# A change to a kernel

A Trainium2 kernel in Tile. Each change is traced through the code before it is run; then its result is given, and at the end why.

## The inputs

The reference program's inputs, by name, type and shape:

~~~text
L0_attn_x: float32 [16, 256, 256]
L0_attn_wq: float32 [256, 256]
L0_attn_wk: float32 [64, 256]
L0_attn_wv: float32 [64, 256]
L0_attn_wo: float32 [256, 256]
L0_ffn_Wr: float32 [8, 256]
L0_ffn_Wg: float32 [8, 256, 128]
L0_ffn_Wu: float32 [8, 256, 128]
L0_ffn_Wd: float32 [8, 128, 256]
L0_ffn_Wg_s: float32 [256, 128]
L0_ffn_Wu_s: float32 [256, 128]
L0_ffn_Wd_s: float32 [128, 256]
L1_attn_qkv_w: float32 [3072, 256]
L1_attn_g_w: float32 [2048, 256]
L1_attn_b_w: float32 [16, 256]
L1_attn_gk_w: float32 [16, 256]
L1_attn_conv_w: float32 [3072, 4]
L1_attn_out_norm_w: float32 [128]
L1_attn_o_w: float32 [256, 2048]
L1_ffn_lut: float32 [16]
L1_ffn_gate_idx: int32 [688, 256]
L1_ffn_up_idx: int32 [688, 256]
L1_ffn_down_idx: int32 [256, 688]
~~~

## The kernel

This version passes the check below. Parts that the changes do not touch are left out, as marked.

~~~python
from contextlib import ExitStack
from itertools import cycle
import numpy as np
import concourse.bass as bass
import concourse.tile as tile
from concourse import mybir
from concourse._compat import with_exitstack
F32 = mybir.dt.float32
I32 = mybir.dt.int32
U8 = mybir.dt.uint8
F16 = mybir.dt.float16
BF16 = mybir.dt.bfloat16
F32R = mybir.dt.float32r
AF = mybir.ActivationFunctionType
ALU = mybir.AluOpType
AX = mybir.AxisListType
PSUM = bass.MemoryType.PSUM
DRAM = bass.MemoryType.DRAM
P = 128
B, S, D = 16, 256, 256
NT = B * S // P
NSB = NT // 4
EPS = 1e-5
# ... lines 24 to 27 left out
G = H1 // KV1
LEVELS = (2, 4, 8, 16, 32)
XS = 2.0**12
SMALL = 2.0**-40
WS, NS, OS, HS = 2.0**13, 2.0**10, 20.0, 0.5
PS0_BUFS = {"s": 3, "m": 3, "e": 1, "y": 1}
PS0_ROLE = {"s": "s", "t": "s", "p": "m", "n": "s", "v": "m", "o": "m", "r": "s", "e": "e", "y": "y", "l": "m", "g": "m"}
PS_BUFS = {"pr": 2, "fr": 3, "bk": 3}
INTER1, NLUT = 688, 16
LOOKED_UP = (("gidx", INTER1, D), ("uidx", INTER1, D), ("didx", D, INTER1))
NF = (INTER1 + P - 1) // P
def bcast(ap, axis, n):
    shape = list(ap.shape)
    shape.insert(axis, n)
    return ap.unsqueeze(axis).to_broadcast(shape)
def weave(*parts):
    turns = sorted((lo + (hi - lo) * (k + 0.5) / n, at, g) for at, (g, n, lo, hi) in enumerate((*x, 0, 1)[:4] if len(x) == 2 else x for x in parts) if g is not None for k in range(n))
    for _, _, g in turns:
        next(g, None)
@with_exitstack
def kernel_body(ctx: ExitStack, tc: tile.TileContext, a, out):
    nc = tc.nc
    PE, ACT, DVE, POOL = nc.tensor, nc.scalar, nc.vector, nc.gpsimd
    persist = ctx.enter_context(tc.tile_pool(name="persist", bufs=1))
    dram = ctx.enter_context(tc.tile_pool(name="scratch", bufs=1, space=DRAM))
    psum = None
    ident = persist.tile([P, P], F32, tag="ident", name="ident")
    nc.sync.dma_start(out=ident, in_=a["ident"])
    x = persist.tile([P, NT, D], F32, tag="x", name="x")
    def load_x(tiles):
        nc.sync.dma_start(
            out=x[:, tiles.start : tiles.stop, :],
            in_=a["x"][P * tiles.start : P * tiles.stop, :].rearrange("(n p) d -> p n d", p=P),
        )
    load_x(slice(0, 2))
    neghalf = persist.tile([P, 16], F32, tag="neghalf", name="neghalf")
    POOL.memset(neghalf, -0.5)
    def rsqrt_(t, n):
        POOL.tensor_tensor(t, t, neghalf[:, :n], ALU.pow)
    identh = persist.tile([P, P], F16, tag="identh", name="identh")
    DVE.tensor_copy(identh, ident)
    def normed(pool, name, tiles, xn, scale):
        n = len(tiles)
        st = pool.tile([P, 4, 6], F32, tag="ln_st", name=f"st_{name}", bufs=2)
        mv = pool.tile([P, 4, 2], F32, tag="ln_mv", name=f"mv_{name}", bufs=2)
        rs, shift = (pool.tile([P, 4], F32, tag=f"ln_{k}", name=f"{k}_{name}", bufs=2)[:, :n] for k in ("rs", "shift"))
# ... lines 74 to 81 left out
        for i, t in enumerate(tiles):
            ACT.activation(xn[i], x[:, t, :], AF.Identity, bias=shift[:, i : i + 1], scale=rs[:, i : i + 1])
    def halve(pair, src):
        ACT.copy(pair[0], src)
        DVE.tensor_tensor(pair[1], src, pair[0].bitcast(F32) if pair[0].dtype == F32R else pair[0], ALU.subtract)
    def three(ps, l, r):
        todo = [(c, m, n) for c in range(2) for m, n in ((0, 0), (0, 1), (1, 0))]
        for k, (c, m, n) in enumerate(todo):
            PE.matmul(ps, lhsT=l[m][:, c], rhs=r[n][:, c], start=k == 0, stop=k == len(todo) - 1)
    def normed_pair(pool, tiles, tag, bufs, bank, dt=F32R, scale=1, at="ln_xn"):
        n, nm = len(tiles), f"{tag}_{tiles[0]}"
        xn = pool.tile([P, n, D], F32, tag=at, name=f"xn_{nm}", bufs=1 if at == "ln_xn" else 2)
        normed(pool, nm, tiles, [xn[:, i] for i in range(n)], scale)
        pair = [pool.tile([P, 2, n * P], dt, tag=f"{tag}{m}", name=f"{tag}{m}_{nm}", bufs=bufs) for m in range(2)]
# ... lines 96 to 103 left out
    ones = persist.tile([P, P], F32, tag="ones", name="ones")
    POOL.memset(ones, 1.0)
    def greatest_of(p, bank, ts, name, sizes=()):
        n = len(ts)
        m = p.tile([P, n], F32, tag="mx", name=f"mx_{name}", bufs=2)
        for k, parts in enumerate(ts):
            mk = p.tile([P, len(parts)], F32, tag=f"mk{k}", name=f"mk_{name}_{k}", bufs=2)
# ... lines 111 to 119 left out
        mt = p.tile([n, 1], F32, tag="mt", name=f"mt_{name}", bufs=2)
        DVE.tensor_reduce(mt, pm[:n, :P], AX.X, ALU.max)
        diag = p.tile([n, n], F32, tag="diag", name=f"diag_{name}", bufs=2)
# ... lines 123 to 125 left out
        out = p.tile([P, n], F32, tag="most", name=f"most_{name}", bufs=2)
        DVE.tensor_scalar(out, pb[:, :n], 1e-12, None, ALU.max)
        return out
    def scales(p, most, name, bufs=2):
        n = most.shape[-1]
        up, down = (p.tile([P, n], F32, tag=f"{k}_{name[:2]}", name=f"{k}_{name}", bufs=bufs) for k in ("up", "down"))
        DVE.reciprocal(up, most)
        DVE.tensor_scalar(up, up, WS, None, ALU.mult)
        DVE.tensor_scalar(down, most, 1.0 / (WS * NS), None, ALU.mult)
        return up, down
    def split(pair, t, scale):
        ACT.activation(pair[0], t, AF.Copy, scale=scale)
        DVE.scalar_tensor_tensor(pair[1], t, scale, pair[0], ALU.mult, ALU.subtract)
    def ahead(stage, loads):
        left = [stage(*l) for l in loads[:1]]
        def take(use):
            left.extend(stage(*l) for l in loads[len(left) : len(left) + 1])
            take.at += 1
            return left[take.at - 1]
        take.at = 0
        return take
    def now(g):
        while True:
            try:
                next(g)
            except StopIteration as e:
                return e.value
    wl = {k: dram.tile([2, D, NF * P] if rows > D else [2, NF * P, D], F16, tag=f"wl_{k}", name=f"wl_{k}") for k, rows, cols in LOOKED_UP}
    lut_up, lut_down, gated_up, lut_y = (persist.tile([P, 1], F32, tag=n, name=n) for n in ("lut_up", "lut_down", "gated_up", "lut_y"))
    def lookups(pool, bank):
        R, L = P // NLUT, 688
        def small(n, shape, dt=F32):
            return pool.tile([P] + shape, dt, tag=f"lk_{n}", name=f"lk_{n}", bufs=1)
        lut, value, entry = small("lut", [1]), small("value", [1]), small("entry", [R])
        most, parts = lut_down, small("parts", [2, R], F16)
        all_ = pool.tile([P, L], F32, tag="lk_w", name="lk_all", bufs=1)[:, :NLUT]
# ... lines 162 to 175 left out
        zero = pool.tile([P, L], I32, tag="lk_w", name="lk_zero", bufs=1).bitcast(F16)
# ... lines 177 to 185 left out
        for name in wl:
            flat[name] = dram.tile([P, 2 * L], BF16, tag=f"ix_{name}", name=f"ix_{name}")
            src = a[name].rearrange("(p m) -> p m", p=P)
            for at in range(0, 2 * L, L):
                ix = pool.tile([P, L], I32, tag="lk_w", name=f"ix_{name}_{at}", bufs=1)
                xb = pool.tile([P, L], BF16, tag="lk_o", name=f"xb_{name}_{at}")
# ... lines 192 to 195 left out
        for name, rows, cols in LOOKED_UP:
            n = rows // R
            for c in range(0, cols, P):
                m = min(P, cols - c)
                src = flat[name].rearrange("p m -> (p m)")[c * rows : (c + m) * rows].rearrange("(r m) -> r m", r=R)
                w = pool.tile([P, 2, L], F16, tag="lk_w", name=f"lk_w_{name}_{c}", bufs=1)[:m, :, :rows]
                by_row = w.rearrange("p h (r n) -> p h r n", r=R)
                step = L // m
                for k0 in range(0, n, step):
                    ks = min(step, n - k0)
                    xb = pool.tile([P, L], BF16, tag="lk_x", name=f"xr_{name}_{c}_{k0}")[:, : ks * m]
                    nc.sync.dma_start(out=xb, in_=bcast(src[:, k0 * m : (k0 + ks) * m], 0, NLUT))
                    hot = pool.tile([P, L], F16, tag="lk_o", name=f"hot_{name}_{c}_{k0}")[:, : ks * m]
# ... lines 209 to 215 left out
    conv = persist.tile([P, 24, 4], F32, tag="conv", name="conv")
    onw, onw_size, most_conv = (persist.tile([P, 1], F32, tag=n, name=n) for n in ("onw", "onw_size", "most_conv"))
    beta = persist.tile([P, NT, H1], F32, tag="beta", name="beta")
    xd = [[dram.tile([P, 2, 512], F16, tag=f"xd{s}_{n}", name=f"xd{s}_{n}") for n in range(2)] for s in range(NSB)]
    al_d, dc_d = (dram.tile([NT, H1, P], F32, tag=n, name=n) for n in ("al_d", "dc_d"))
    ws = {}
    halves = lambda k, cols=slice(None): [a[k][c * P : (c + 1) * P, cols] for c in range(2)]
    def weights(j, p, one, stage, early=False):
        home = persist if j % 2 == 0 else p
        tile = lambda name, shape, dt=F32: home.tile([P] + shape, dt, tag=name, name=f"{name}_{j}", bufs=1)
# ... lines 226 to 268 left out
    def gates(p, one):
# ... lines 270 to 272 left out
        st = p.tile([P, 2, 2 * H1], F32, tag="bgk", name="st_bgk", bufs=1)
# ... lines 274 to 277 left out
        bgk = [p.tile([P, 2, 2 * H1], F16, tag=f"bgk{n}", name=f"bgk{n}", bufs=1) for n in range(2)]
        split(bgk, st, up[:, 0:1])
        def of(bs):
# ... lines 281 to 290 left out
            parts = p.tile([P, 512], F32, tag="e32", name=f"ga_{nm}", bufs=3)[:, : 8 * h].rearrange("p (k i n) -> p k i n", k=4, i=n)
# ... lines 292 to 303 left out
            gd = p.tile([P, 4 * H1], F32, tag="gd", name=f"gd_{nm}", bufs=1)[:, :h]
# ... lines 305 to 308 left out
            al, dc = p.tile([P, 512], F32, tag="e32", name=f"al_{nm}", bufs=3)[:h, : 2 * P].rearrange("p (n t) -> n p t", n=2)
# ... lines 310 to 316 left out
    def layer0(l0):
        wpool = l0.enter_context(tc.tile_pool(name="w0", bufs=1))
        p = l0.enter_context(tc.tile_pool(name="a", bufs=2))
        def bank(name, tag, dt=F32):
            return psum.tile([P, 512 if dt == F32 else 1024], dt, tag=PS0_ROLE[tag], name=name, bufs=PS0_BUFS[PS0_ROLE[tag]])
        def load(name, shape, src, queue=nc.scalar):
            t = wpool.tile(list(shape), F32, tag=name, name=f"w_{name}")
            queue.dma_start(out=t, in_=src)
            return t
        def load_pair(name, shape, srcs):
            pair = [wpool.tile([P] + list(shape), F32R, tag=f"{name}{m}", name=f"w_{name}{m}") for m in range(2)]
            for n, (at, src) in enumerate(srcs):
                hi, lo = (at(t) for t in pair)
                st = p.tile([P, 512], F32, tag="e32", name=f"st_{name}_{n}", bufs=3)
                st = st[:, : hi.shape[1] * hi.shape[2]].rearrange("p (c n) -> p c n", c=hi.shape[1])
                nc.sync.dma_start(out=st, in_=src)
                halve((hi, lo), st)
            return pair
# ... lines 335 to 339 left out
        for n in ("cmask", "cmaskT"):
            st = p.tile([P, P], F32, tag="t1", name=f"st_{n}", bufs=1)
            nc.sync.dma_start(out=st, in_=a[n])
            mb.append(wpool.tile([P, P], BF16, tag=n, name=f"w_{n}"))
            DVE.tensor_copy(mb[-1], st)
        identb = wpool.tile([P, P], BF16, tag="identb", name="identb")
        DVE.tensor_copy(identb, ident)
        Qt, Kt, V, qd, kd = [], [], [], [], []
        zero, one_ = (p.tile([P, S], BF16, tag=f"h{n}", name=k) for n, k in enumerate(("zero", "one")))
        POOL.memset(zero, 0.0)
        POOL.memset(one_, 1.0)
        for n in range(3):
            Qt.append(wpool.tile([P, 4, 4, 2, P], BF16, tag=f"Qt{n}", name=f"Qt{n}"))
            Kt.append(wpool.tile([P, 2, 4, S], BF16, tag=f"Kt{n}", name=f"Kt{n}"))
# ... lines 354 to 358 left out
            qd.append(dram.tile([51, 2, 16 * S], BF16, tag=f"qd{n}", name=f"qd{n}"))
            kd.append(dram.tile([6, 8, 2, 2, 4 * S], BF16, tag=f"kd{n}", name=f"kd{n}"))
            nc.sync.dma_start(out=qd[n][48:].rearrange("n f (h t) -> (n f h) t", t=S), in_=zero[:96])
        for n in range(4):
            V.append(wpool.tile([P, 2, KV0, 25], BF16, tag=f"V{n}", name=f"V{n}"))
            POOL.memset(V[n][:, :, :, 0:1], 1.0)
        def prepare(b):
# ... lines 366 to 369 left out
            t1 = p.tile([P, 3, S], F32, tag="t1", name=f"t1_{b}", bufs=1)
            both = p.tile([P, 9 * S // 2], F32, tag="both", name=f"both_{b}", bufs=1)
            t2 = both[:, : 3 * S].rearrange("p (n t) -> p n t", n=3)
            def two(k, n0):
                ps = bank(f"{k}_{b}", "p").rearrange("p (n t) -> p n t", n=2)
                for n in range(2):
                    three(ps[:, n], [t[:, :, (n0 + n) * P : (n0 + n + 1) * P] for t in wqkv], xT)
                return ps
# ... lines 378 to 383 left out
            kv = p.tile([P, S], F32, tag="kv", name=f"kv_{b}", bufs=1)
# ... lines 385 to 409 left out
            vf = p.tile([P, 2, KV0, 8], F32, tag="sums", name=f"vf_{b}", bufs=1)
# ... lines 411 to 417 left out
        def greatest(b):
# ... lines 419 to 425 left out
            nm = p.tile([P, 2, 32], F32, tag="nm", name=f"nm_{b}")
# ... lines 427 to 442 left out
            np_ = p.tile([P, 2, 3, 32], BF16, tag="np", name=f"np_{b}", bufs=1)
            rest = p.tile([P, 2, 32], F32, tag="nr", name=f"nr_{b}", bufs=1)
# ... lines 445 to 451 left out
            nt = p.tile([96, S], BF16, tag="nt", name=f"nt_{b}", bufs=1)
            DVE.tensor_copy(nt, pt[:96, :S])
            nd = dram.tile([96, S], BF16, tag="nd", name=f"nd_{b}", bufs=2)
# ... lines 455 to 459 left out
        def attention(b):
            qt, kt, v = Qt[b % 3], Kt[b % 3], V[b % 4]
            on = p.tile([P, 2, D], F32, tag="on", name=f"on_{b}", bufs=1)
            def weights(g):
                g2, half = g // 2, g % 2
                eh, el = [], []
                for n, (k, i) in enumerate(((0, 0), (0, 1), (1, 1))):
# ... lines 467 to 470 left out
                    e32 = p.tile([P, 4, P], F32, tag="e32", name=f"e32_{b}_{g}_{n}", bufs=3)
                    ACT.activation(e32, ps, AF.Exp, scale=SC0)
                    for name, es in (("eh", eh), ("el", el)):
                        es.append(p.tile([P, 4, P], F16, tag=name, name=f"{name}_{b}_{g}_{n}", bufs=5))
# ... lines 475 to 478 left out
            def values(g, eh, el, po):
# ... lines 480 to 487 left out
                sums = p.tile([P, 2, 8, 8], F32, tag="sums", name=f"sums_{b}_{g}", bufs=1)
# ... lines 489 to 504 left out
            oT = [p.tile([P, 2, S], F32R, tag=f"oT{m}", name=f"oT{m}_{b}", bufs=1) for m in range(2)]
# ... lines 506 to 517 left out
        def route(bs, xT):
# ... lines 519 to 521 left out
            lT = p.tile([P, 512], F32, tag="e32", name=f"lT_{b}", bufs=3)[:NE, :T]
            DVE.tensor_copy(lT, pr[:NE, :T])
            pl = bank(f"pl_{b}", "r")[:, : n * NE].rearrange("p (i e) -> p i e", i=n)
            for i in range(n):
                PE.transpose(pl[:, i, :], lT[:, i * P : (i + 1) * P], ident[:NE, :NE])
            yield
            def small(k, w=NE):
                return p.tile([P, 4, w], F32, tag=f"rt_{k}", name=f"rt_{k}_{b}", bufs=1)[:, :n]
# ... lines 530 to 532 left out
            for k, l in enumerate((l1, l2)):
                m, eq, first, one = small(f"m{k}", 1), small("eq"), small(f"f{k}", 1), small(f"one{k}")
                DVE.tensor_reduce(m[:, :, 0], l, AX.X, ALU.max)
                DVE.tensor_tensor(eq, l, m.to_broadcast([P, n, NE]), ALU.is_equal)
                DVE.tensor_tensor(eq, eq, bcast(iota8, 1, n), ALU.mult)
                DVE.tensor_reduce(first[:, :, 0], eq, AX.X, ALU.max)
                DVE.tensor_tensor(one, eq, first.to_broadcast([P, n, NE]), ALU.is_equal)
                top.append(m)
                hot.append(one)
                if k == 0:
                    DVE.scalar_tensor_tensor(l2, one, -1e30, l1, ALU.mult, ALU.add)
                yield
            d, w1, w2 = small("d", 1), small("w1", 1), small("w2", 1)
            DVE.tensor_tensor(d, top[1], top[0], ALU.subtract)
            ACT.activation(d, d, AF.Exp, scale=experts_down[0][:, 3:4])
            DVE.tensor_scalar(w1, d, 1.0, None, ALU.add)
            DVE.reciprocal(w1, w1)
# ... lines 550 to 555 left out
            for i in range(n):
                PE.transpose(pc[:NE, i * P : (i + 1) * P], cs[:, i, :], ident)
            cT = p.tile([P, 512], F32, tag="e32", name=f"cT_{b}", bufs=3)[:NE, :T]
            ACT.copy(cT, pc[:NE, :T])
            cd = dram.tile([NE, 2 * S], F32, tag="cd", name=f"cd_{b}", bufs=2)
# ... lines 561 to 563 left out
        def ready(bs):
            xT = normed_pair(p, range(2 * bs[0], 2 * bs[-1] + 2), "xT2", 2, lambda n: bank(n, "r"), F16, NS)
            yield
            cd = yield from route(bs, xT)
            for k, b in enumerate(bs):
                at = slice(k * S, (k + 1) * S)
                routed[b] = [t[:, :, at] for t in xT], cd[:, at]
            yield
        def experts(b):
            xT, comb = routed.pop(b)
            last = b == B - 1
            y = bank(f"ye_{b}", "v" if last else "y").rearrange("p (i n) -> p i n", i=2)
            order, cbs = [NE] + list(range(NE)), {}
            def fetch(e):
                if e < NE:
                    cbs[e] = p.tile([P, S], F32, tag="cb", name=f"cb_{b}_{e}", bufs=3)
                    nc.sync.dma_start(out=cbs[e], in_=bcast(comb[e], 0, P))
            def up(e):
                fetch(0 if e == NE else e + 1)
                pgu = bank(f"pgu_{b}_{e}", "s" if last else "e").rearrange("p (n t) -> p n t", n=2)
                for n, w in enumerate((wg, wu)):
                    three(pgu[:, n], [t[:, e] for t in w], xT)
                h = p.tile([P, S], F32, tag="h", name=f"h_{b}_{e}")
                ACT.activation(h, pgu[:, 0], AF.Tanh, scale=half_down[:, 0:1])
                yield
                DVE.scalar_tensor_tensor(h, h, 1.0, pgu[:, 1], ALU.add, ALU.mult)
                DVE.scalar_tensor_tensor(h, pgu[:, 0], 0.5 * HS / (WS * NS) ** 2, h, ALU.mult, ALU.mult)
                if e < NE:
                    POOL.tensor_tensor(h, h, cbs.pop(e), ALU.mult)
                pair = [p.tile([P, S], F16, tag=f"h{m}", name=f"h{m}_{b}_{e}") for m in range(2)]
                ACT.copy(pair[0], h)
                POOL.tensor_tensor(pair[1], h, pair[0], ALU.subtract)
                yield
                return pair
            def down(e, pair):
                for i in range(2):
                    for k, (m, n) in enumerate(((0, 0), (0, 1), (1, 0))):
                        PE.matmul(
                            y[:, i], lhsT=pair[m][:, i * P : (i + 1) * P], rhs=wd[n][:, e, :],
                            start=e == order[0] and i == k == 0, stop=e == order[-1] and i == 1 and k == 2)
            h = yield from up(order[0])
# ... lines 605 to 614 left out
        def pieces(name, rearr):
            return [(name, rearr(a[name][e : e + 2])) for e in range(0, NE, 2)] + [(name, rearr(a[f"{name}_s"].unsqueeze(0)))]
        def bring(name, src):
            t = p.tile([P, 512], F32, tag="st", name=f"st_{name}_{src.offset}")
            t = t[:, : src.shape[1] * src.shape[2]].rearrange("p (c n) -> p c n", c=src.shape[1])
            nc.sync.dma_start(out=t, in_=src)
            return t
        srcs = [pieces(n, lambda t: t.rearrange("e (c p) n -> p (e c) n", p=P)) for n in ("wg", "wu")]
        srcs.append(pieces("wd", lambda t: t.rearrange("e p n -> p e n")))
        wr32 = load("wr32", [P, 2, NE], cpn(a["wrT"]), nc.sync)
        half_down, y_down = (wpool.tile([P, 1], F32, tag=n, name=n) for n in ("half_down", "y_down"))
        experts_down = []
        def pair_of(name, shape):
            return [wpool.tile([P] + shape, F16, tag=f"{name}{m}", name=f"w_{name}{m}") for m in range(2)]
        wg, wu, wd, wr = pair_of("wg", [NE + 1, 2, INTER0]), pair_of("wu", [NE + 1, 2, INTER0]), pair_of("wd", [NE + 1, D]), pair_of("wr", [2, NE])
        def expert_weights():
            order = (NE // 2, *range(NE // 2))
# ... lines 632 to 634 left out
            up_, down = scales(wpool, most, "experts", 1)
            experts_down.append(down)
            DVE.tensor_scalar(half_down, down[:, 0:1], 0.5, None, ALU.mult)
            DVE.tensor_tensor(y_down, most[:, 0:1], most[:, 1:2], ALU.mult)
            DVE.scalar_tensor_tensor(y_down, y_down, 1.0 / (HS * WS), most[:, 2:3], ALU.mult, ALU.mult)
            split(wr, wr32, up_[:, 3:4])
            for n in order:
                for k, w in enumerate((wg, wu, wd)):
                    at = [t[:, 2 * n : min(2 * n + 2, NE + 1)] for t in w]
                    split(at if k == 2 else [t.rearrange("p e c n -> p (e c) n") for t in at], take("split"), up_[:, k : k + 1])
                    yield
        of = []
        def ready_gates():
            of.append((yield from gates(p, lambda n: bank(n, "g"))))
        def to_gates(bs):
            yield from of[0](bs)
        def stage(name, src):
            t = p.tile([P, 512], F32, tag="st", name=f"st_{name}")[:, : src.shape[-1]]
            nc.sync.dma_start(out=t, in_=src)
            return t
        STREAMS = ((prepare, 7, -3.4, -2.4), (greatest, 26, -1.7, -0.55), (attention, 34, 0, 0.9))
        TOGETHER = [(0,)] + [(b, b + 1) for b in range(1, B - 3, 2)] + [(b,) for b in range(B - 3, B)]
        READY, EXPERTS, GATES = (5, 1.15, 1.5), (28, 1.5, 2.4), (3, 3.3, 3.8)
        TAIL = {
            B - 4: ((1.15, 1.5), (1.5, 2.35), (3.2, 3.6)), B - 3: ((1.3, 1.6), (2.2, 2.95), (2.95, 3.2)),
            B - 2: ((1.25, 1.5), (1.95, 2.6), (2.6, 2.8)), B - 1: ((0.97, 1.15), (1.6, 2.2), (2.2, 2.4))}
        LOOK, LOAD, EXW, GTW = (120, 1, 16), (26, 5, 16), (31, -2.4, 1), (3, 1, 1.2)
        todo = [(make(b), n, b + lo, b + hi) for b in range(B) for make, n, lo, hi in STREAMS]
        for bs in TOGETHER:
            b, n = bs[-1], len(bs)
            (r0, r1), (e0, e1), (g0, g1) = TAIL[b] if b in TAIL else (READY[1:], EXPERTS[1:], GATES[1:])
            todo.append((ready(bs), READY[0], b + r0, b + r1))
            for k in range(n):
                at = b + e0 + k * (e1 - e0)
                todo.append((experts(bs[k]), EXPERTS[0], at, at + e1 - e0))
            todo.append((to_gates(bs), GATES[0], b + g0, b + g1))
        weave(*todo, (lookups(p, lambda n: bank(n, "l")), *LOOK), (weights(0, p, lambda n: bank(n, "g"), stage, True), *LOAD), (expert_weights(), *EXW), (ready_gates(), *GTW))
    def attention1(l1):
        gated_delta(tc, l1, a, x, ident, identh, ones, psum, (xd, al_d, dc_d, beta), ws, weights, rsqrt_, ffn)
    def ffn(p, bank):
        of = {}
        def bring():
            tile = lambda tag, shape, name: persist.tile([P] + shape, F16, tag=tag, name=name, bufs=1)
            of["wg1"] = [tile(f"wqkv{m}", [2, NF * P], f"wg1{m}") for m in range(2)]
            of["wd1"] = [(tile(f"woa{m}", [NF - 2, D], f"wd1{m}"), tile(f"wga{m}", [2, 2 * D], f"wd2{m}")[:, 0].rearrange("p (n d) -> p n d", n=2)) for m in range(2)]
            for m in range(2):
                nc.sync.dma_start(out=of["wg1"][m], in_=wl["gidx"][m].rearrange("(c p) n -> p c n", p=P))
                for t, n0 in zip(of["wd1"][m], (0, NF - 2)):
                    nc.sync.dma_start(out=t, in_=wl["didx"][m, n0 * P : (n0 + t.shape[1]) * P].rearrange("(n p) d -> p n d", p=P))
            yield
        def feed(b):
            xT = normed_pair(p, range(2 * b, 2 * b + 2), "xT4", 1, lambda n: bank(n, "pr"), F16, NS, "Tf")
            yield
            h = [p.tile([P, NF, S], F16, tag=f"h{m}", name=f"h{m}_{b}", bufs=1) for m in range(2)]
            for n in range(NF):
                wu1 = p.tile([P, 2, 2, P], F16, tag="wu1", name=f"wu1_{b}_{n}")
                for m in range(2):
                    nc.sync.dma_start(out=wu1[:, m], in_=wl["uidx"][m, :, n * P : (n + 1) * P].rearrange("(c p) n -> p c n", p=P))
                ps = bank(f"fgu_{b}_{n}", "pr").rearrange("p (k t) -> p k t", k=2)
                three(ps[:, 0], [t[:, :, n * P : (n + 1) * P] for t in of["wg1"]], xT)
                three(ps[:, 1], [wu1[:, m] for m in range(2)], xT)
                sg = p.tile([P, 512], F32, tag="Tf", name=f"sg1_{b}_{n}", bufs=2)[:, :S]
                ACT.activation(sg, ps[:, 0], AF.Silu, scale=lut_down[:, 0:1])
                yield
                DVE.scalar_tensor_tensor(sg, sg, gated_up[:, 0:1], ps[:, 1], ALU.mult, ALU.mult)
                ACT.copy(h[0][:, n], sg)
                POOL.tensor_tensor(h[1][:, n], sg, h[0][:, n], ALU.subtract)
                yield
            py = bank(f"fy_{b}", "bk").rearrange("p (i n) -> p i n", i=2)
            for i in range(2):
                at = slice(i * P, (i + 1) * P)
                todo = [(n, m, o) for n in range(NF) for m, o in ((0, 0), (0, 1), (1, 0))]
                for k, (n, m, o) in enumerate(todo):
                    w = of["wd1"][o][n // (NF - 2)][:, n % (NF - 2)]
                    PE.matmul(py[:, i, :], lhsT=h[m][:, n, at], rhs=w, start=k == 0, stop=k == len(todo) - 1)
                yield
# ... lines 711 to 715 left out
    for phase in (layer0, attention1):
        with ExitStack() as stack:
            psum = stack.enter_context(tc.tile_pool(name=f"ps_{phase.__name__}", bufs=1, space=PSUM))
            phase(stack)
def gated_delta(tc, ctx, a, x, ident, identh, ones, psum, made, ws, weights, rsqrt_, ffn):
    nc = tc.nc
    PE, ACT, DVE, POOL = nc.tensor, nc.scalar, nc.vector, nc.gpsimd
    xd, al_d, dc_d, beta = made
    wp = ctx.enter_context(tc.tile_pool(name="w2", bufs=1))
    p = ctx.enter_context(tc.tile_pool(name="b", bufs=2))
    def bank(name, tag, dt=F32):
        return psum.tile([P, 512 if dt == F32 else 1024], dt, tag=tag, name=name, bufs=PS_BUFS[tag])
    one = lambda name: bank(name, "pr")
    def const(name, shape=(P, P), dt=F32):
        t = wp.tile(list(shape), dt, tag=name, name=f"c_{name}")
        nc.sync.dma_start(out=t, in_=a[name])
        return t
    nf = p.tile([P, 512], F32, tag="Tf", name="nf", bufs=2)[:, :P]
    nc.sync.dma_start(out=nf, in_=a["nbefore"])
    nbefore = wp.tile([P, P], F16, tag="nbefore", name="nbefore")
    DVE.tensor_copy(nbefore, nf)
    x0 = wp.tile([P, P // 2, 2], F16, tag="x0", name="x0")
    for c in range(2):
        DVE.tensor_scalar(x0[:, :, c], ident.rearrange("p (m two) -> p m two", two=2)[:, :, 0], XS, None, ALU.mult)
    nident = wp.tile([P, P], F16, tag="nident", name="nident")
    DVE.tensor_scalar(nident, ident, -XS, None, ALU.mult)
    masks = p.tile([P, 512], F32, tag="Tf", name="masks", bufs=2)[:, :384].rearrange("p (n e) -> p n e", n=6)
    nc.sync.dma_start(out=masks, in_=a["blocks"])
    masks8 = wp.tile([P, 5, G, 64], U8, tag="masks8", name="masks8")
    DVE.tensor_copy(masks8, bcast(masks[:, 1:], 2, G))
    pairs = wp.tile([P, 64], F32, tag="pairs", name="pairs")
    DVE.scalar_tensor_tensor(pairs, ident.rearrange("p (e two) -> p e two", two=2)[:, :, 1], XS / SMALL, masks[:, 0], ALU.mult, ALU.add)
    odd = {s: masks8[:, n] for n, s in enumerate(LEVELS)}
    def three(ps, w, wcols, xs, xcols, flip=False):
        todo = [(c, m, n) for c in range(2) for m, n in ((0, 0), (0, 1), (1, 0))]
        for k, (c, m, n) in enumerate(todo):
            l, r = w[m][:, c, wcols], xs[n][:, c, xcols]
            PE.matmul(ps, lhsT=r if flip else l, rhs=l if flip else r, start=k == 0, stop=k == len(todo) - 1)
    def project(s, j, xT, w, r):
        nm = f"{s}_{j}"
        eq = p.tile([P, 4, G], F32, tag="eq", name=f"eq_{nm}", bufs=3)
        raw, tags = {}, cycle(("pr", "bk") if s == j == 0 else ("pr",))
        for n, ct in (("k", G), ("v", G + 1)) + tuple((h, h) for h in range(G)):
            ps = bank(f"pr_{nm}_{n}", next(tags))
            three(ps, w["wqkv"], slice(ct * P, (ct + 1) * P), xT, slice(0, 512))
            acc = p.tile([P, 512], F32, tag="acc", name=f"acc_{nm}_{n}", bufs=2)
            ACT.activation(acc, ps, AF.Copy, scale=w["cv"][:, ct, 3:4])
            to, frm = acc.rearrange("p (b t) -> p b t", b=2), ps.rearrange("p (b t) -> p b t", b=2)
            yield
# ... lines 765 to 769 left out
            else:
                if n == 0:
                    q = p.tile([P, G, 512], F32, tag="q", name=f"q_{nm}")
                    r.update(q=q)
                dst = q[:, n, :]
            ACT.activation(dst, acc, AF.Silu)
# ... lines 776 to 779 left out
            if n == "k":
                pk = bank(f"pk_{nm}", "pr").rearrange("p (i d) -> p i d", i=4)
                for i in range(4):
                    PE.transpose(pk[:, i, :], raw["k"][:, i * P : (i + 1) * P], ident)
                ss = p.tile([P, 4], F32, tag="kss", name=f"kss_{nm}")
                k2 = p.tile([P, P], BF16, tag="sq", name=f"k2_{nm}", bufs=1)
                for i in range(4):
                    ACT.activation(k2, pk[:, i, :], AF.Square, accum_out=ss[:, i : i + 1])
                DVE.tensor_scalar(ss, ss, 1e-6, None, ALU.add)
                rsqrt_(ss, 4)
                k = p.tile([P, 4, P], F32, tag="k", name=f"k_{nm}")
                for i in range(4):
                    ACT.activation(k[:, i, :], pk[:, i, :], AF.Copy, scale=ss[:, i : i + 1])
                r.update(k=k)
                yield
            elif n != "v":
                pq = bank(f"pq_{nm}_{n}", "pr")[:, :4]
                for i in range(4):
                    PE.matmul(pq[:, i : i + 1], lhsT=q2[:, i * P : (i + 1) * P], rhs=ones[:, 0:1], start=True, stop=True)
                DVE.tensor_scalar(eq[:, :, n], pq, 1e-6, w["sv"][:, 1:2], ALU.add, ALU.mult)
                yield
            else:
                pv = bank(f"pv_{nm}", "pr")
                for i in range(4):
                    PE.transpose(pv[:, i * P : (i + 1) * P], raw["v"][:, i * P : (i + 1) * P], ident)
                v = p.tile([P, 4, P], F32, tag="v", name=f"v_{nm}", bufs=3)
                ACT.activation(v.rearrange("p i d -> p (i d)"), pv, AF.Copy, scale=w["sv"][:, 0:1])
                vh = p.tile([P, 2, P], F16, tag="vh", name=f"vh_{nm}", bufs=3)
                DVE.tensor_copy(vh, v.rearrange("p (b c) d -> p b c d", c=2)[:, :, 0, :])
                pt = bank(f"kn_{nm}", "pr")
                for i in range(4):
                    PE.transpose(pt[:, i * P : (i + 1) * P], r["k"][:, i, :], ident)
                kT = p.tile([P, 512], F32, tag="kT", name=f"kT_{nm}")
                ACT.copy(kT, pt)
                r.update(v=v, vh=vh, kT=kT)
                yield
        r.update(eq=eq)
        yield
    def decays(s, j, b, r):
        nm, hs = f"{s}_{j}_{b}", slice(G * j, G * j + G)
        Dm = [p.tile([P, G, P], F32, tag=f"Dm{c}", name=f"Dm{c}_{nm}", bufs=4 + c) for c in range(2)]
        for c in range(2):
            nc.sync.dma_start(out=Dm[c], in_=bcast(al_d[4 * s + 2 * b + c, hs, :], 0, P))
        yield
        for c in range(2):
            bI = p.tile([P, G, P], F32, tag="bI", name=f"bI_{nm}_{c}", bufs=1)
            POOL.tensor_tensor(bI, bcast(ident, 1, G), bcast(beta[:, 4 * s + 2 * b + c, hs], 2, P), ALU.mult)
            flat = lambda t: t.rearrange("p h t -> p (h t)")
            DVE.tensor_tensor_scan(flat(Dm[c]), flat(Dm[c]), flat(bI), 0.0, ALU.mult, ALU.add)
            yield
        end = p.tile([P, G], F32, tag="end", name=f"end_{nm}", bufs=5)
        DVE.tensor_copy(end, Dm[0][:, :, P - 1])
        r.update(A=Dm, end=end)
        yield
    def front(s, j, b, pr, r):
        nm, A = f"{s}_{j}_{b}", r["A"]
        XT = p.tile([P, G, P, 2], F16, tag="XT", name=f"XT_{nm}", bufs=4)
        even_cols = lambda t: t.bitcast(I32).rearrange("p (m two) -> p m two", two=2)[:, :, 0]
        POOL.tensor_copy(
            even_cols(XT.rearrange("p h t c -> p (h t c)")).rearrange("p (h n) -> p h n", h=G), bcast(x0.rearrange("p t c -> p (t c)").bitcast(I32), 1, G))
        cols = lambda c: slice((2 * b + c) * P, (2 * b + c + 1) * P)
        pk = bank(f"kk_{nm}", "fr")[:, : 2 * P].rearrange("p (c t) -> p c t", c=2)
        for c in range(2):
            PE.matmul(pk[:, c, :], lhsT=pr["kT"][:, cols(c)], rhs=pr["kT"][:, cols(c)], start=True, stop=True)
        kk = p.tile([P, 2, P], F32, tag="kk", name=f"kkm_{nm}", bufs=1)
        DVE.tensor_tensor(kk, pk, bcast(nbefore, 1, 2), ALU.mult)
        yield
        Th = [p.tile([P, G, P], F16, tag=f"Th{c}", name=f"Th{c}_{nm}", bufs=3 + c) for c in range(2)]
        Tl = [p.tile([P, G, P], F16, tag=f"Tl{c}", name=f"Tl{c}_{nm}", bufs=3 + c) for c in range(2)]
        for c in range(2):
            Tf = p.tile([P, 512], F32, tag="Tf", name=f"Tf_{nm}_{c}", bufs=2).rearrange("p (h t) -> p h t", h=G)
            POOL.tensor_tensor(Tf, A[c], bcast(kk[:, c, :], 1, G), ALU.mult)
            ACT.copy(Th[c], Tf)
            POOL.tensor_tensor(Tl[c], Tf, Th[c], ALU.subtract)
            yield
        for c in range(2):
            DVE.scalar_tensor_tensor(
                XT.rearrange("p h (n two) c -> p h n two c", two=2)[:, :, :, 1, c],
                Th[c].rearrange("p h (n two) -> p h n two", two=2)[:, :, :, 1], SMALL, bcast(pairs, 1, G), ALU.add, ALU.mult)
        X = p.tile([P, G, P, 2], F16, tag="X", name=f"X_{nm}")
        words = lambda t: t.rearrange("p h t c -> p (h t c)").bitcast(F32)
        DVE.transpose(words(X), words(XT))
        yield
        for s_ in LEVELS:
# ... lines 864 to 869 left out
            Y = p.tile([P, 2, G, 64], F16, tag="Y", name=f"Y_{nm}_{s_}")
            ACT.activation(Y, py, AF.Copy, scale=XS**-2)
            yield
            for c in range(2):
                for h in range(G):
                    PE.matmul(pz[:, c, h, :], lhsT=XT[:, h, :, c], rhs=Y[:, c, h, :], start=True, stop=True)
            DVE.copy_predicated(
                X.rearrange("p h (n two e) c -> p (h n) two e c", two=2, e=s_)[:, :, 0],
                bcast(odd[s_].rearrange("p h (n e) -> p (h n) e", e=s_), 3, 2), pz.rearrange("p c h (n e) -> p (h n) e c", e=s_),
            )
            yield
# ... lines 881 to 883 left out
        dB = p.tile([P, G, P], F32, tag="dB", name=f"dB_{nm}", bufs=1)
        nc.scalar.dma_start(out=dB, in_=bcast(dc_d[4 * s + 2 * b + 1, G * j : G * j + G, :], 0, P))
        r.update(Th=Th, Tl=Tl, dB=dB)
        px = bank(f"XT_{nm}", "fr", F16).rearrange("p (c h t) -> p c h t", c=2, h=G)
        py = bank(f"Y_{nm}_64", "fr").rearrange("p (c h n) -> p c h n", c=2, h=G)
# ... lines 889 to 891 left out
        Y = p.tile([P, 2, G, 64], F16, tag="Y", name=f"Y_{nm}_64")
        ACT.activation(Y, py, AF.Copy, scale=XS**-2)
        for c in range(2):
            for h in range(G):
                PE.transpose(px[:, c, h, :], X[:, h, :, c], identh)
        XF = XT.rearrange("p h t c -> p (h t c)").rearrange("p (c h t) -> p c h t", c=2, h=G)
# ... lines 898 to 905 left out
        for c in range(2):
            pa = bank(f"qk_{nm}_{c}", "fr").rearrange("p (h t) -> p h t", h=G)
            PE.matmul(pa, lhsT=pr["kT"][:, cols(c)], rhs=pr["q"][:, :, cols(c)], start=True, stop=True)
            DVE.tensor_tensor(A[c], A[c], pa, ALU.mult)
            yield
        r.update(XF=XF)
    def back(s, j, b, pr, xT, w, r):
        nm = f"{s}_{j}_{b}"
        A, XF, Th, Tl, v = r["A"], r["XF"], r["Th"], r["Tl"], pr["v"]
        def ps(n):
            return bank(f"{n}_{nm}", "bk").rearrange("p (h d) -> p h d", h=G)
        def half(n, dt=F32, bufs=1):
            return p.tile([P, G, P], dt, tag=n, name=f"{n}_{nm}", bufs=bufs)
        def per_head(fn):
            for h in range(G):
                fn(h)
        def gate(h2):
            pg = bank(f"g_{nm}_{h2}", "pr").rearrange("p (h t) -> p h t", h=2)
            for h in (h2, h2 + 1):
                three(pg[:, h - h2, :], w["wg"], slice(h * P, (h + 1) * P), xT, slice(b * S, (b + 1) * S))
            ACT.activation(sg[:, h2 : h2 + 2, :], pg, AF.Silu, scale=w["gdown"][:, 0:1])
        def solve(c, rh, rf):
            z0 = ps(f"z0{c}")
            per_head(lambda h: PE.matmul(z0[:, h, :], lhsT=XF[:, c, h, :], rhs=rh(h), start=True, stop=True))
            zh = half(f"zh{c}", F16)
            ACT.activation(zh, z0, AF.Copy, scale=1.0 / XS)
            yield
            pp = ps(f"pp{c}")
            PE.matmul(pp, lhsT=nident, rhs=zh, start=True, stop=False)
            for m in (Th[c], Tl[c]):
                per_head(lambda h: PE.matmul(pp[:, h, :], lhsT=m[:, h, :], rhs=zh[:, h, :], start=False, stop=m is Tl[c] and h == G - 1))
            res = half("res", F16, 2)
            DVE.scalar_tensor_tensor(res, pp, 1.0 / XS, rf, ALU.mult, ALU.add)
            yield
            dz = ps(f"dz{c}")
            per_head(lambda h: PE.matmul(dz[:, h, :], lhsT=XF[:, c, h, :], rhs=res[:, h, :], start=True, stop=True))
            z = half("z")
            DVE.scalar_tensor_tensor(z, dz, 1.0 / XS, zh, ALU.mult, ALU.add)
            yield
            return z
        f = p.tile([P, 2, G], F32, tag="f", name=f"f_{nm}")
        sq = p.tile([P, P], BF16, tag="sq", name=f"sq_{nm}", bufs=1)
        def finish(c, o):
            per_head(lambda h: ACT.activation(sq, o[:, h, :], AF.Square, accum_out=f[:, c, h : h + 1]))
            DVE.scalar_tensor_tensor(f[:, c], f[:, c], 1.0 / DK, pr["eq"][:, 2 * b + c, :], ALU.mult, ALU.add)
            rsqrt_(f[:, c], G)
            O = half("O")
            per_head(lambda h: ACT.activation(O[:, h, :], o[:, h, :], AF.Copy, scale=f[:, c, h : h + 1]))
            yield
            return O
        def gated(c, O):
            pt = ps(f"ot{c}")
            per_head(lambda h: PE.transpose(pt[:, h, :], O[:, h, :], ident))
            tc_ = slice(c * P, (c + 1) * P)
            DVE.scalar_tensor_tensor(sg[:, :, tc_], pt, w["out"][:, 0:1], sg[:, :, tc_], ALU.mult, ALU.mult)
            pair = half("gh", F16), half("gl", F16)
            ACT.copy(pair[0], sg[:, :, tc_])
            POOL.tensor_tensor(pair[1], sg[:, :, tc_], pair[0], ALU.subtract)
            return pair
        def add(c, pair):
            py = bank(f"y_{nm}_{c}", "bk")[:, :D]
            todo = [(h, m, n) for h in range(G) for m, n in ((0, 0), (0, 1), (1, 0))]
            for k, (h, m, n) in enumerate(todo):
                PE.matmul(py, lhsT=pair[m][:, h, :], rhs=w["wo"][n][:, h, :], start=k == 0, stop=k == len(todo) - 1)
            xb = x[:, 4 * s + 2 * b + c, :]
            return DVE.scalar_tensor_tensor(xb, py, w["out"][:, 1:2], xb, ALU.mult, ALU.add)
        kb, kd, qd = half("kb"), half("kd"), half("qd", bufs=2)
        now = slice((2 * b + 1) * P, (2 * b + 2) * P)
        POOL.tensor_tensor(kb, bcast(pr["k"][:, 2 * b, :], 1, G), bcast(r["end"], 2, P), ALU.mult)
        POOL.tensor_tensor(kd, bcast(pr["kT"][:, now], 1, G), r["dB"], ALU.mult)
        POOL.tensor_tensor(qd, pr["q"][:, :, now], r["dB"], ALU.mult)
        z0 = yield from solve(0, lambda h: pr["vh"][:, b, :], bcast(v[:, 2 * b, :], 1, G))
        st = ps("st")
        per_head(lambda h: PE.matmul(st[:, h, :], lhsT=kb[:, h, :], rhs=z0[:, h, :], start=True, stop=True))
        S0 = half("S0")
        ACT.copy(S0, st)
        yield
# ... lines 983 to 986 left out
        per_head(lambda h: PE.matmul(ks[:, h, :], lhsT=kd[:, h, :], rhs=S0[:, h, :], start=True, stop=True))
        R, Rh = half("R"), half("Rh", F16)
        DVE.tensor_tensor(R, bcast(v[:, 2 * b + 1, :], 1, G), ks, ALU.subtract)
        ACT.copy(Rh, R)
        yield
        O0 = yield from finish(0, o0)
        sg = p.tile([P, G, S], F32, tag="sg", name=f"sg_{nm}", bufs=1)
        gate(0)
        yield
        z1 = yield from solve(1, lambda h: Rh[:, h, :], R)
        gate(2)
        yield
# ... lines 999 to 1002 left out
        yield
        pair = gated(0, O0)
        yield
        O1 = yield from finish(1, o1)
        add(0, pair)
        yield
        pair = gated(1, O1)
        yield
        r["last"] = add(1, pair)
        yield
    steps = [(s, j) for j in range(KV1) for s in range(NSB)]
    units = [(n, b) for n in range(len(steps)) for b in range(2)]
    xTs, prs, rs = {}, {}, {}
    def stage(name, src):
        t = p.tile([P, 512], F32, tag="Tf", name=f"st_{name}", bufs=2)[:, : src.shape[-1]]
        nc.sync.dma_start(out=t, in_=src)
        return t
    def projected(n):
        s, j = steps[n]
        xTs[n] = [p.tile([P, 2, 512], F16, tag=f"xT3{m}", name=f"xT3{m}_{s}_{j}", bufs=3) for m in range(2)]
        for d, t in zip(xd[s], xTs[n]):
            nc.sync.dma_start(out=t, in_=d)
        prs[n] = {}
        yield from project(s, j, xTs[n], ws[j], prs[n])
    def unit(make, *more):
        def of(i):
            n, b = units[i]
            s, j = steps[n]
            yield from make(s, j, b, *[m[n] for m in more], *([ws[j]] if make is back else []), rs.setdefault(i, {}))
        return of
    PROJECT, WEIGHTS = (37, -3.03, -1.03), (26, -13, -6)
    STREAMS1 = ((unit(decays), 4, -2.3, -2.08), (unit(front, prs), 24, -2.07, -0.33), (unit(back, prs, xTs), 18, 0.1, 1.78))
    FFN_WEIGHTS, FFN = (1, 48.8, 49.4), (16, 2.4, 3.4)
# ... lines 1036 to 1043 left out
def _constants():
# ... lines 1045 to 1047 left out
    turns = [np.repeat(ang.T, 32, axis=0), np.tile(np.repeat(ang.T, 16, axis=0), (2, 1))]
# ... lines 1049 to 1051 left out
    c = {
        "ident": (p == f).astype(np.float32),
        "cos": cos,
        "sin": sin, "cosk": cosk, "sink": sink,
# ... lines 1056 to 1058 left out
        "rows8": np.tile(np.eye(P // NLUT), (NLUT, 1)).astype(np.float32),
# ... lines 1060 to 1065 left out
def _laid_out(i):
# ... lines 1067 to 1071 left out
    wqkv = np.concatenate([q, side(k), side(k[::-1])], axis=0)
    blocks = lambda t: np.concatenate([t[:, c : c + P].ravel() for c in range(0, t.shape[1], P)])
    d = {
        "x": f("L0_attn_x").reshape(B * S, D),
        "wqkvT": wqkv.T,
        "woT": f("L0_attn_wo").T,
        "wrT": f("L0_ffn_Wr").T,
        "wg": f("L0_ffn_Wg"), "wu": f("L0_ffn_Wu"), "wd": f("L0_ffn_Wd"),
        "wg_s": f("L0_ffn_Wg_s"), "wu_s": f("L0_ffn_Wu_s"), "wd_s": f("L0_ffn_Wd_s"),
        "qkvT": f("L1_attn_qkv_w").T,
# ... lines 1082 to 1086 left out
        "lut": f("L1_ffn_lut"),
        "gidx": blocks(f("L1_ffn_gate_idx")), "uidx": blocks(f("L1_ffn_up_idx")), "didx": blocks(f("L1_ffn_down_idx")),
    }
    d.update(_constants())
    return {k: np.ascontiguousarray(v) for k, v in d.items()}
def build(arrays):
    import concourse.bacc as bacc
    nc = bacc.Bacc("TRN2", target_bir_lowering=False, num_devices=1)
    aps = {
        k: nc.dram_tensor(f"in_{k}", v.shape, mybir.dt.from_np(v.dtype), kind="ExternalInput").ap() for k, v in arrays.items()
    }
    out = nc.dram_tensor("out_0", (B * S, D), F32, kind="ExternalOutput").ap()
    with tile.TileContext(nc, schedule_with_timeline_sim=True) as tc:
        kernel_body(tc, aps, out)
    return nc
def kernel(**inputs):
    from concourse.bass_utils import run_bass_kernel_spmd
    arrays = _laid_out(inputs)
    nc = build(arrays)
    r = run_bass_kernel_spmd(nc, [{f"in_{k}": v for k, v in arrays.items()}], core_ids=[0])
    return r.results[0]["out_0"].reshape(B, S, D)
~~~

## The check

Each version is built for the chip and then run in the instruction-level simulator with its race detector on. The run must end, and the outputs must be finite and agree with the reference within bounds. A version can fail by a data race, a semaphore race, a deadlock, NaN or inf, wrong values, a read of memory that it has not written, or a refusal by the build. The simulator fills memory that was never written with NaN and refuses most reads of bytes that still belong to an earlier tile. Tile gives a tile its slot at its first write; tiles of one tag take their slots in the order in which the code first writes them, while other ready work may be reordered; a deadlock over slots is found when the kernel is built.

## Change 1, to the kernel above

~~~diff
--- before.py
+++ after.py
@@ -676,9 +676,14 @@
         def bring():
             tile = lambda tag, shape, name: persist.tile([P] + shape, F16, tag=tag, name=name, bufs=1)
             of["wg1"] = [tile(f"wqkv{m}", [2, NF * P], f"wg1{m}") for m in range(2)]
-            of["wd1"] = [(tile(f"woa{m}", [NF - 2, D], f"wd1{m}"), tile(f"wga{m}", [2, 2 * D], f"wd2{m}")[:, 0].rearrange("p (n d) -> p n d", n=2)) for m in range(2)]
+            for m in range(2):
+                wd, both, wu = tile(f"woa{m}", [NF - 2, D], f"wd1{m}"), tile(f"wga{m}", [2, 2 * D], f"wdu{m}"), p.tile([P, 2, (NF - 2) * P], F16, tag=f"wu1{m}", name=f"wu1{m}", bufs=1)
+                of.setdefault("wd1", []).append((wd, both[:, 0].rearrange("p (n d) -> p n d", n=2)))
+                of.setdefault("wu1", []).append((both[:, 1].rearrange("p (c n) -> p c n", c=2), wu))
             for m in range(2):
                 nc.sync.dma_start(out=of["wg1"][m], in_=wl["gidx"][m].rearrange("(c p) n -> p c n", p=P))
+                for t, n0 in zip(of["wu1"][m], (0, 2)):
+                    nc.sync.dma_start(out=t, in_=wl["uidx"][m, :, n0 * P : n0 * P + t.shape[2]].rearrange("(c p) n -> p c n", p=P))
                 for t, n0 in zip(of["wd1"][m], (0, NF - 2)):
                     nc.sync.dma_start(out=t, in_=wl["didx"][m, n0 * P : (n0 + t.shape[1]) * P].rearrange("(n p) d -> p n d", p=P))
             yield
@@ -687,12 +692,9 @@
             yield
             h = [p.tile([P, NF, S], F16, tag=f"h{m}", name=f"h{m}_{b}", bufs=1) for m in range(2)]
             for n in range(NF):
-                wu1 = p.tile([P, 2, 2, P], F16, tag="wu1", name=f"wu1_{b}_{n}")
-                for m in range(2):
-                    nc.sync.dma_start(out=wu1[:, m], in_=wl["uidx"][m, :, n * P : (n + 1) * P].rearrange("(c p) n -> p c n", p=P))
                 ps = bank(f"fgu_{b}_{n}", "pr").rearrange("p (k t) -> p k t", k=2)
                 three(ps[:, 0], [t[:, :, n * P : (n + 1) * P] for t in of["wg1"]], xT)
-                three(ps[:, 1], [wu1[:, m] for m in range(2)], xT)
+                three(ps[:, 1], [t[n > 1][:, :, (n - 2 * (n > 1)) * P : (n + 1 - 2 * (n > 1)) * P] for t in of["wu1"]], xT)
                 sg = p.tile([P, 512], F32, tag="Tf", name=f"sg1_{b}_{n}", bufs=2)[:, :S]
                 ACT.activation(sg, ps[:, 0], AF.Silu, scale=lut_down[:, 0:1])
                 yield
@@ -787,10 +789,10 @@
                     ACT.activation(k2, pk[:, i, :], AF.Square, accum_out=ss[:, i : i + 1])
                 DVE.tensor_scalar(ss, ss, 1e-6, None, ALU.add)
                 rsqrt_(ss, 4)
-                k = p.tile([P, 4, P], F32, tag="k", name=f"k_{nm}")
+                k, k1 = (p.tile([P, 2, P], F32, tag=t, name=f"{t}_{nm}", bufs=n) for t, n in (("k", 2), ("k1", 1)))
                 for i in range(4):
-                    ACT.activation(k[:, i, :], pk[:, i, :], AF.Copy, scale=ss[:, i : i + 1])
-                r.update(k=k)
+                    ACT.activation((k, k1)[i % 2][:, i // 2, :], pk[:, i, :], AF.Copy, scale=ss[:, i : i + 1])
+                r.update(k=k, k1=k1)
                 yield
             elif n != "v":
                 pq = bank(f"pq_{nm}_{n}", "pr")[:, :4]
@@ -808,7 +810,7 @@
                 DVE.tensor_copy(vh, v.rearrange("p (b c) d -> p b c d", c=2)[:, :, 0, :])
                 pt = bank(f"kn_{nm}", "pr")
                 for i in range(4):
-                    PE.transpose(pt[:, i * P : (i + 1) * P], r["k"][:, i, :], ident)
+                    PE.transpose(pt[:, i * P : (i + 1) * P], (r["k"], r["k1"])[i % 2][:, i // 2, :], ident)
                 kT = p.tile([P, 512], F32, tag="kT", name=f"kT_{nm}")
                 ACT.copy(kT, pt)
                 r.update(v=v, vh=vh, kT=kT)
@@ -958,7 +960,7 @@
             per_head(lambda h: PE.transpose(pt[:, h, :], O[:, h, :], ident))
             tc_ = slice(c * P, (c + 1) * P)
             DVE.scalar_tensor_tensor(sg[:, :, tc_], pt, w["out"][:, 0:1], sg[:, :, tc_], ALU.mult, ALU.mult)
-            pair = half("gh", F16), half("gl", F16)
+            pair = half("Rh", F16), half("gl", F16)
             ACT.copy(pair[0], sg[:, :, tc_])
             POOL.tensor_tensor(pair[1], sg[:, :, tc_], pair[0], ALU.subtract)
             return pair
@@ -971,7 +973,7 @@
             return DVE.scalar_tensor_tensor(xb, py, w["out"][:, 1:2], xb, ALU.mult, ALU.add)
         kb, kd, qd = half("kb"), half("kd"), half("qd", bufs=2)
         now = slice((2 * b + 1) * P, (2 * b + 2) * P)
-        POOL.tensor_tensor(kb, bcast(pr["k"][:, 2 * b, :], 1, G), bcast(r["end"], 2, P), ALU.mult)
+        POOL.tensor_tensor(kb, bcast(pr["k"][:, b, :], 1, G), bcast(r["end"], 2, P), ALU.mult)
         POOL.tensor_tensor(kd, bcast(pr["kT"][:, now], 1, G), r["dB"], ALU.mult)
         POOL.tensor_tensor(qd, pr["q"][:, :, now], r["dB"], ALU.mult)
         z0 = yield from solve(0, lambda h: pr["vh"][:, b, :], bcast(v[:, 2 * b, :], 1, G))
~~~

### Trace

1. Hunks in order.
   - `bring`: the tile of tag `wga{m}` is now held in `both`. Its half 0 keeps the last two `wd1` blocks and its half 1 takes `wu1` blocks 0 and 1. New tiles `wu1{m}` of `[P, 2, 512]` F16 come from `p`, and there are two new loads of `wl["uidx"]` per `m`.
   - `feed`: the per-`n` `wu1` tile and its two DMAs go. The matmuls read `of["wu1"]`.
   - `project`: `k` `[P,4,P]` with 2 buffers becomes `k` `[P,2,P]` with 2 buffers and `k1` `[P,2,P]` with 1. The transposes select between them.
   - `gated`: the first half of the pair moves from tag `gh` to tag `Rh`, 1 buffer.
   - `back`: `kb` reads `pr["k"][:, b, :]` instead of `2 * b`.

2. Do the `uidx` slices fit? `NF = (688+127)//128 = 6`, so `wl["uidx"]` is `[2, 256, 768]`. The first target is `both[:, 1]`, 512 elements viewed as `c=2, n=256`, and takes columns 0:256. The second is `[P,2,512]` with `n0=2` and takes columns 256:768. Both match their sources.

3. Which columns does `feed` read? For n=0 and n=1, `t[0]` is read at 0:128 and 128:256. For n=2, `t[1]` is read at 0:128, which is uidx column 256. For n=5 it is 384:512, which is uidx column 640. These are the removed loads' columns. `of["wd1"]` still gives `both[:, 0]` for n=4 and n=5, so `n // 4 == 1` still picks the right tile. The two halves of `both` are disjoint. Each half has one DMA writer in `bring`, and the matmuls depend on those writes by tile. The left-out lines place `bring` and the feeds; `FFN_WEIGHTS` remains the same.

4. Space in pool `p`, per partition. The pair is indexed by `G`; views such as `(h t)` of a 512-wide bank with t=128 give G=4.
   - Removed: old `wu1` 2×1024 B, old `k` 2×2048 B, `gh` 1024 B. Total 7168 B.
   - Added: `wu1{m}` 2×2048 B, `k` 2×1024 B, `k1` 1024 B. Total 7168 B.

   Growth is zero.

5. Is the `k` split consistent? The writes go to `(k, k1)[i % 2][:, i // 2]`, so i=0 and 2 land in k[0] and k[1], and i=1 and 3 in k1[0] and k1[1]. The transposes use the same mapping. `kb` wanted chunk `2*b`, which is k[b]. Operands stay F32 in SBUF, legal for GpSimd and TensorE.

6. Can `k1` with one slot block? Its only printed readers are the transposes in the `v` branch of the same `project`, which follows the `k` branch. `PROJECT` spans 2.00 (−3.03 to −1.03), and each step owns two units. If projects are placed one per step, the next `k1` is written after the previous one's transposes in code order. The placing lines are left out. No cycle is visible.

7. Now the tag `Rh`. `half` gives one slot, so all its tiles form one chain in code order. Within one unit:
   - `ACT.copy(Rh, R)` writes `Rh`.
   - `solve(1, lambda h: Rh[:, h, :], R)` reads it in its first matmuls.
   - `gated(0, O0)` writes the first high half, and `add(0, pair)` reads it.
   - `gated(1, O1)` writes the second, and `add(1, pair)` reads it.

   Alone, each tile's last reader precedes the next tile's writer. Do neighbouring units overlap?

8. `unit(back, prs, xTs), 18, 0.1, 1.78` has a span of 1.68, longer than the spacing of 1 that the units' relative times imply. So unit i+1 starts while unit i is unfinished. `weave` puts turn k at lo + 1.68·(k+0.5)/18. Turns by the printed yields:
   - 0 to 2: `solve(0)`
   - 3: `S0`
   - 4: `Rh`
   - 5: `finish(0)`
   - 6: `gate(0)`
   - 7: the `solve(1)` matmuls that read `Rh`
   - 8, 9: the rest of `solve(1)`
   - 10: `gate(2)`
   - 11: the left-out lines 999 to 1002
   - 12: `gated(0)`
   - 13: `finish(1)`
   - 14: `add(0)`
   - 15: `gated(1)`
   - 16: `add(1)`

9. Times relative to unit i:
   - `gated(0)` of i: 0.1 + 1.68·12.5/18 = 1.267
   - `add(0)` of i: 1.453
   - `Rh` write of i+1: 1.1 + 1.68·4.5/18 = 1.520
   - `gated(1)` of i: 0.1 + 1.68·15.5/18 = 1.547
   - `add(1)` of i: 1.640
   - `solve(1)` read of `Rh` of i+1: 1.1 + 1.68·7.5/18 = 1.800

   The order in the one slot is therefore high half 0 of i, then `Rh` of i+1, then high half 1 of i. The last must wait until the matmuls of turn 7 of unit i+1 have read `Rh`.

10. The printed yields number 17 against a count of 18, so a left-out line might hold one more. If it lies in 983 to 986, `Rh` of i+1 is at 1.613, `gated(1)` at 1.640, `add(1)` at 1.733 and the read at 1.893. If it lies in 999 to 1002, the four are 1.520, 1.640, 1.733 and 1.800. The order is the same in each case.

11. Can the matmul that frees `Rh` be moved ahead? Other ready work may be reordered, so code order alone does not close the cycle. Its output, however, is `z0 = ps(f"z0{c}")`, tag `bk`. `add(1)` of unit i takes `bank(f"y_{nm}_{c}", "bk")` at 1.640, before `z01` of unit i+1 at 1.800. Tiles of one tag are first written in code order, so `z01` cannot be first written until `y_..._1` is. The first matmul of `y_..._1` has `lhsT=pair[0]`, the high half from `gated(1)`. Having 3 `bk` buffers does not alter that order.

12. The cycle:
    - `ACT.copy(pair[0], sg...)` of unit i, c=1, waits for the slot of `Rh` of unit i+1.
    - That slot is released only after the `z01` matmuls of unit i+1.
    - Those wait their turn in tag `bk` behind the `y_..._1` matmul of unit i.
    - That matmul reads the pair that the waiting copy should write.

    The old tag `gh` ran half 0 of i, half 1 of i (1.547), half 0 of i+1 (2.267), and `Rh` ran one per unit, so neither chain crossed units this way. The first overlapping pair, units 0 and 1, already meets it.

13. The remaining place is `gl`. It keeps its own tag and order. Its Pool subtract also reads `pair[0]` and so stalls with it, adding no second fault.

14. Weighing: the `uidx` residency and the `k` split agree in indices and bytes. The shared slot of `Rh` forms a closed wait through tag `bk` for overlapping `back` units, under every placement of the possible hidden yield. The only reservation is that the lines handing the streams to `weave` are left out. The forecast is a slot deadlock found while the kernel is built, before any value is computed.

Verdict before the run: it deadlocks (chance of passing: 5 in 100).

### Result

The version deadlocked.

~~~text
DeadlockException: Deadlock detected!
Tile XT_2_0_1_20445 (needed by I-20446, InstTensorCopy from kernel.py::840) is waiting for a slot of tag 'XT' of pool 'b' (bufs=4); all of that tag's slots are held by XT_0_0_1_18953, XT_1_0_0_19223, XT_1_0_1_19554, XT_2_0_0_20013.
Tile Dm1_3_0_0_20837 (needed by I-20839, InstDMACopy from kernel.py::824) is waiting for a slot of tag 'Dm1' of pool 'b' (bufs=5); all of that tag's slots are held by Dm1_0_0_1_18911, Dm1_1_0_0_19179, Dm1_1_0_1_19490, Dm1_2_0_0_19933, Dm1_2_0_1_20367.
Tile kb_1_0_1_20530 (needed by I-20533, InstTensorTensor from kernel.py::976) is waiting for a slot of tag 'kb' of pool 'b' (bufs=1); all of that tag's slots are held by kb_1_0_0_20087.
Tile Dm0_3_0_0_20836 (needed by I-20838, InstDMACopy from kernel.py::824) is waiting for a slot of tag 'Dm0' of pool 'b' (bufs=4); all of that tag's slots are held by Dm0_1_0_0_19178, Dm0_1_0_1_19489, Dm0_2_0_0_19932, Dm0_2_0_1_20366.
Tile Rh_0_0_0_19895 (needed by I-19897, InstTensorCopy from kernel.py::964) is waiting for a slot of tag 'Rh' of pool 'b' (bufs=1); all of that tag's slots are held by Rh_0_0_1_19885.
Tile dB_2_0_0_20649 (needed by I-20650, InstDMACopy from kernel.py::887) is waiting for a slot of tag 'dB' of pool 'b' (bufs=1); all of that tag's slots are held by dB_1_0_1_20193.
Tile sg_0_0_1_19963 (needed by I-19977, InstActivation from kernel.py::928) is waiting for a slot of tag 'sg' of pool 'b' (bufs=1); all of that tag's slots are held by sg_0_0_0_19506.
Tile bI_3_0_0_1_20884 (needed by I-20885, InstTensorTensor from kernel.py::828) is waiting for a slot of tag 'bI' of pool 'b' (bufs=1); all of that tag's slots are held by bI_3_0_0_0_20864.
Tile kd_1_0_1_20531 (needed by I-20534, InstTensorTensor from kernel.py::977) is waiting for a slot of tag 'kd' of pool 'b' (bufs=1); all of that tag's slots are held by kd_1_0_0_20088.
[cut]
~~~

## Trying a fix

Steps 9 and 12 found this fault. The message's `Rh_0_0_0_19895`, needed at line 964, is unit 0's second high half. Its only slot is held by `Rh_0_0_1_19885`, unit 1's right-hand side. The high half needs other storage without growth; `res` has two 1024 B slots.

~~~diff
--- before.py
+++ after.py
@@ -961,5 +961,5 @@
             tc_ = slice(c * P, (c + 1) * P)
             DVE.scalar_tensor_tensor(sg[:, :, tc_], pt, w["out"][:, 0:1], sg[:, :, tc_], ALU.mult, ALU.mult)
-            pair = half("Rh", F16), half("gl", F16)
+            pair = half("res", F16, 2), half("gl", F16)
             ACT.copy(pair[0], sg[:, :, tc_])
             POOL.tensor_tensor(pair[1], sg[:, :, tc_], pair[0], ALU.subtract)
~~~

`Rh` is again written once per unit. In `res`, the next unit's first residual (1.240) is read by 1.333, before high half 1 at 1.547. High half 0 is read by 1.453, before the next second residual at 1.893. Two slots suffice, also with the hidden yield, and space does not grow. The main risks are the left-out stream placement and a fault that the deadlock hid in the `k` or `wu1` split. Chance of passing: 88 in 100.

The patched version passed the check.

The run confirms that the patched version builds and passes with the `uidx` loads, the `k` split and its own `k1` tag, all tested together, none alone; it was not run on a chip. The patch cures the fault without growth. It gives up the high halves' independence of the `res` tag, whose first writes now run across `back` units. That `Rh_0_0_0_19895` is the second half is inferred from the turns, because its name does not print the half. The hidden yield is a guess at left-out lines.

## Why change 1 failed

Tiles of one tag take their slots in the code order of their first writes, and `weave` sets that order across overlapping `back` units. A tile may wait for a slot only if the slot's holder can be read to its end without that tile. In the failing version the holder's reader stood behind the waiting tile's own reader in tag `bk`. Before the change `gh` held high halves only, and `Rh` held one tile per unit.

On a chip. The build stops while the instructions are being ordered, so no program exists and nothing reaches a chip.

The trace in hindsight. The forecast was right. Steps 8 to 12 decided it, and they hold. The turns (1.267, 1.453, 1.520, 1.547, 1.640, 1.800) and the 7,168 B on each side recount exactly. Step 8 took the spacing of 1 from relative times, and step 10 guessed at a hidden yield; the message shows that the next unit's `Rh` did come first. Step 6 rested on left-out lines; the patched version keeps `k1` as it is and passes, so its one slot does not block there. Step 11's `bk` link is not printed in the cut message; it comes from the code and the rule of first writes.

To carry over. When a tile is moved into another tag inside generators that are woven, list that tag's first writes across the overlapping units, and count them against its slots. Then check that no reader of a slot's holder itself waits, for example through data or through another tag's first-write order, for the tile next in line.
